# A change to a kernel

A Trainium2 kernel in Tile for eight cores. Each change is traced through the code before it is run; then its result is given, and at the end why.

## The inputs

From the reference program:

~~~python
kernel_name = 'mk_sandwich_d1_jaxref_r8_258cbe'
~~~

The reference program's inputs, by name, type and shape, before any split over the cores:

~~~text
L0_attn_x: bfloat16 [4, 1024, 256]
L0_attn_q_w: bfloat16 [256, 256]
L0_attn_k_w: bfloat16 [256, 256]
L0_attn_v_w: bfloat16 [256, 256]
L0_attn_q_b: bfloat16 [256]
L0_attn_k_b: bfloat16 [256]
L0_attn_v_b: bfloat16 [256]
L0_attn_out_w: bfloat16 [256, 256]
L0_attn_out_b: bfloat16 [256]
L0_ffn_ln1_w: bfloat16 [256]
L0_ffn_ln2_w: bfloat16 [256]
L0_ffn_Wq: bfloat16 [256, 256]
L0_ffn_Wk: bfloat16 [256, 256]
L0_ffn_Wv: bfloat16 [256, 256]
L0_ffn_Wo: bfloat16 [256, 256]
L0_ffn_A: bfloat16 [256, 16]
L0_ffn_B: bfloat16 [16, 1024]
L0_ffn_W_in_base: bfloat16 [1024, 256]
L0_ffn_W_up_base: bfloat16 [1024, 256]
L0_ffn_W_down: bfloat16 [256, 1024]
~~~

## The kernel

This version passes the check below.

~~~python
import numpy as np
import concourse.tile as tile
import concourse.bass as bass
from concourse import mybir
from concourse.libnrt import PhysicalAddress, get_dma_mask_from_physical, logical_to_physical_core_id
F = mybir.ActivationFunctionType
A = mybir.AluOpType
X = mybir.AxisListType
f32, f16, bf16, i32 = mybir.dt.float32, mybir.dt.float16, mybir.dt.bfloat16, mybir.dt.int32
NEG = -1.0e30
MS = 64.0
GROUPS = [list(range(8))]
def input_shard_spec():
    return {"L0_attn_x": (("core_a", "core_b"), None, None)}
def _consts():
    perm = np.zeros((2, 128, 128), np.float16)
    mask = np.zeros((2, 64, 128), np.float32)
    for h in range(2):
        for i in range(64):
            perm[h, 64 * h + i, i] = 1
            perm[h, 64 * (1 - h) + i, 64 + i] = 1
        mask[h, :, :64] = np.where(np.arange(64)[None, :] <= np.arange(64)[:, None], 0.0, NEG)
        mask[h, :, 64:] = 0.0 if h == 1 else NEG
    mask = np.stack([np.tile(m.reshape(2, 32, 128).transpose(1, 0, 2), (4, 1, 1)) for m in mask])
    sel = np.zeros((128, 2, 64), np.float32)
    for p in range(128):
        for b in range(2):
            sel[p, b, 32 * b + p % 32] = 1
    r1 = np.zeros((128, 8, 32), np.float16)
    r2 = np.zeros((128, 8, 32), np.float16)
    fold = np.zeros((128, 128), np.float16)
    for h in range(8):
        for d in range(16):
            r1[h * 16 + d, h, d] = 1
            r2[h * 16 + d, h, d] = 1
            if d < 8:
                r1[h * 16 + d + 8, h, 16 + d] = -1
            else:
                r1[h * 16 + d - 8, h, 16 + d] = 1
    kc = np.zeros((128, 1), np.float32)
    for h in range(4):
        for d in range(16):
            fold[32 * h + d, 32 * h + d] = 1
            fold[32 * h + 16 + d, 32 * h + d] = 1
        kc[32 * h + 16: 32 * h + 18] = -MS
    shn = np.zeros((128, 128), np.float16)
    for h in range(4):
        shn[32 * h:32 * h + 32, 32 * h + 16] = 1.0 / 384
    inv = 1.0 / 10000.0 ** (np.arange(0, 16, 2, dtype=np.float32) / np.float32(16))
    fr = np.arange(1024, dtype=np.float32)[:, None] * inv.astype(np.float32)[None]
    emb = np.concatenate([fr, fr], -1).astype(np.float32)
    cs = np.concatenate([np.cos(emb), np.sin(emb)], -1).T.astype(np.float32)
    rope = np.tile(cs, (4, 1)).reshape(128, 8, 2, 64)
    return perm, mask, sel, r1.reshape(128, 256), r2.reshape(128, 256), fold, shn, kc, np.ascontiguousarray(rope)
def kernel(tc, ins, outs):
    nc = tc.nc
    out = outs[0]
    I = {k: v for k, v in ins.items()}
    PE, ACT, DVE, POOL = nc.tensor, nc.scalar, nc.vector, nc.gpsimd
    perm_n, mask_n, sel_n, r1_n, r2_n, fold_n, shn_n, kc_n, rope_n = _consts()
    perm_d = nc.inline_tensor(perm_n, name="c_perm")
    mask_d = nc.inline_tensor(mask_n, name="c_mask")
    sel_d = nc.inline_tensor(sel_n, name="c_sel")
    r1_d = nc.inline_tensor(r1_n, name="c_r1")
    r2_d = nc.inline_tensor(r2_n, name="c_r2")
    fold_d = nc.inline_tensor(fold_n, name="c_fold")
    shn_d = nc.inline_tensor(shn_n, name="c_shn")
    off_n = np.zeros((128, 1), np.float32)
    off_n[16::32] = -1.5 / 16
    off_d = nc.inline_tensor(off_n, name="c_off")
    kc_d = nc.inline_tensor(kc_n, name="c_kc")
    rope_d = nc.inline_tensor(rope_n, name="c_rope")
    id32_d = nc.inline_tensor(np.eye(128, dtype=np.float32), name="c_id32")
    from contextlib import ExitStack
    with ExitStack() as st:
        cp = st.enter_context(tc.sbuf_pool(name="cp", bufs=1))
        wp = st.enter_context(tc.sbuf_pool(name="wp", bufs=2))
        pp = st.enter_context(tc.sbuf_pool(name="pp", bufs=4))
        sp = st.enter_context(tc.sbuf_pool(name="sp", bufs=4))
        big = st.enter_context(tc.psum_pool(name="big", bufs=2))
        acc = st.enter_context(tc.psum_pool(name="acc", bufs=1))
        fil = st.enter_context(tc.psum_pool(name="fil", bufs=3))
        def C(shape, dt, name, tag=None):
            return cp.tile(shape, dt, name=name, tag=tag or name)
        def BIG(dt=f32, n=1024):
            return big.tile([128, n], dt, name="bg", tag="bg")
        acc_t = acc.tile([128, 2, 256], f32, name="acc_t")
        turn = {"acc": 0}
        def ACC():
            turn["acc"] ^= 1
            return acc_t[:, turn["acc"], :]
        def MIS(dt=f32):
            return fil.tile([128, 512 if dt == f32 else 1024], dt, name="fl", tag="fl")
        def evac(o, i, eng=None):
            if eng == "act":
                nc.scalar.copy(out=o, in_=i)
            else:
                nc.vector.tensor_copy(out=o, in_=i)
        pid = nc.sync.partition_id()
        pid_p = nc.gpsimd.partition_id()
        h = pid % 2
        x_d = I["L0_attn_x"]
        xall = C([128, 8, 256], bf16, "xall")
        xr = x_d[0].rearrange("(s p) d -> p s d", p=128)
        for q in range(4):
            nc.sync.dma_start(out=xall[:, 2 * q:2 * q + 2, :], in_=xr[:, 2 * q:2 * q + 2, :])
        wn = {}
        for nm in ["q", "k", "v", "out"]:
            t = C([128, 2, 256], bf16, "wn_" + nm)
            nc.scalar.dma_start(out=t[:], in_=I[f"L0_attn_{nm}_w"].rearrange("(c p) i -> p c i", p=128))
            wn[nm] = t
        r1 = C([128, 256], f16, "r1"); nc.sync.dma_start(out=r1[:], in_=r1_d[:, :])
        perm = C([128, 128], f16, "perm")
        nc.sync.dma_start(out=perm[:], in_=perm_d[bass.ds(h, 1), :, :].rearrange("a p c -> p (a c)"))
        ident = C([128, 128], f16, "ident"); nc.sync.dma_start(out=ident[:], in_=perm_d[0])
        identb = C([128, 128], bf16, "identb"); nc.vector.tensor_copy(out=identb[:], in_=ident[:])
        rope = C([128, 8, 2, 64], f32, "rope")
        nc.sync.dma_start(out=rope[:, :, 0, :], in_=rope_d[:, :, bass.ds(h, 1), :].rearrange("p s a i -> p s (a i)"))
        nc.sync.dma_start(out=rope[:, :, 1, :], in_=rope_d[:, :, bass.ds(1 - h, 1), :].rearrange("p s a i -> p s (a i)"))
        fold = C([128, 128], f16, "fold"); nc.sync.dma_start(out=fold[:], in_=fold_d[:, :])
        shn = C([128, 128], f16, "shn"); nc.sync.dma_start(out=shn[:], in_=shn_d[:, :])
        mhalf = C([128, 4], f32, "mhalf"); nc.gpsimd.memset(mhalf[:], -0.5)
        off = C([128, 1], f32, "off"); nc.sync.dma_start(out=off[:], in_=off_d[:, :])
        kc = C([128, 1], f32, "kc"); nc.sync.dma_start(out=kc[:], in_=kc_d[:, :])
        bqk = C([128, 2, 2], bf16, "bqk")
        nc.gpsimd.dma_start(out=bqk[:, 0, :], in_=I["L0_attn_q_b"].rearrange("(c p) -> p c", p=128))
        nc.gpsimd.dma_start(out=bqk[:, 1, :], in_=I["L0_attn_k_b"].rearrange("(c p) -> p c", p=128))
        brow = C([1, 2, 256], bf16, "brow")
        nc.gpsimd.dma_start(out=brow[0:1, 0, :], in_=I["L0_attn_v_b"].rearrange("(o d) -> o d", o=1))
        nc.gpsimd.dma_start(out=brow[0:1, 1, :], in_=I["L0_attn_out_b"].rearrange("(o d) -> o d", o=1))
        ones = C([1, 128], bf16, "ones"); nc.gpsimd.memset(ones[:], 1.0)
        id32 = C([128, 128], f32, "id32"); nc.sync.dma_start(out=id32[:], in_=id32_d[:, :])
        xown = C([128, 4, 256], bf16, "xown")
        xh = x_d[0].rearrange("(t s o i) d -> i s t o d", s=2, o=2, i=64)
        for s2 in range(2):
            nc.sync.dma_start(out=xown[64 * s2:64 * s2 + 64, :, :],
                              in_=xh[:, s2, :, bass.ds(h, 1), :].rearrange("i t a d -> i t (a d)"))
        r2 = C([128, 256], f16, "r2"); nc.sync.dma_start(out=r2[:], in_=r2_d[:, :])
        mask = C([128, 2, 128], bf16, "mask")
        nc.gpsimd.dma_start(out=mask[:], in_=mask_d[bass.ds(pid_p % 2, 1), :, :, :].rearrange("a p b c -> p (a b) c"))
        sel = C([128, 2, 64], bf16, "sel"); nc.gpsimd.dma_start(out=sel[:], in_=sel_d[:, :, :])
        for nm in ["Wq", "Wk", "Wv", "Wo"]:
            t = C([128, 2, 256], bf16, "wn_" + nm)
            nc.sync.dma_start(out=t[:], in_=I["L0_ffn_" + nm].rearrange("(c p) i -> p c i", p=128))
            wn[nm] = t
        am = C([128, 2, 16], bf16, "am")
        nc.sync.dma_start(out=am[:], in_=I["L0_ffn_A"].rearrange("(c p) r -> p c r", p=128))
        bm = C([16, 1024], bf16, "bm"); nc.sync.dma_start(out=bm[:], in_=I["L0_ffn_B"][:, :])
        lnw = C([128, 2, 2], bf16, "lnw")
        nc.gpsimd.dma_start(out=lnw[:, 0, :], in_=I["L0_ffn_ln1_w"].rearrange("(c p) -> p c", p=128))
        nc.gpsimd.dma_start(out=lnw[:, 1, :], in_=I["L0_ffn_ln2_w"].rearrange("(c p) -> p c", p=128))
        lnwf = C([128, 2, 2], f32, "lnwf"); nc.gpsimd.tensor_copy(out=lnwf[:], in_=lnw[:])
        win = C([128, 2, 8, 256], bf16, "win")
        for k, nm in enumerate(["W_in_base", "W_up_base"]):
            nc.sync.dma_start(out=win[:, k], in_=I["L0_ffn_" + nm].rearrange("(c p) i -> p c i", p=128))
        wdn = C([128, 2, 1024], bf16, "wdn")
        nc.sync.dma_start(out=wdn[:], in_=I["L0_ffn_W_down"].rearrange("(c p) i -> p c i", p=128))
        CH = ((0, 4), (4, 2), (6, 2))
        aown = [C([128, 2, n, 64], f16, f"aown{c}") for c, (_, n) in enumerate(CH)]
        aoth = [C([128, 2, n, 64], f16, f"aoth{c}") for c, (_, n) in enumerate(CH)]
        gat = [C([128, 8, 256], bf16, f"gat{t}") for t in range(4)]
        for t in gat + aoth:
            nc.gpsimd.memset(t[:], 0.0)
        yout = [C([128, 256], bf16, f"yout{t}") for t in range(4)]
        def rsqrt(y, v):
            n = v.shape[-1]
            b = sp.tile([128, 4], f32, name="rs_b", tag="rs_b")[:, 0:n]
            nc.vector.tensor_scalar(b.bitcast(i32), v.bitcast(i32), 1, None, A.logical_shift_right)
            nc.vector.tensor_scalar(y.bitcast(i32), b.bitcast(i32), -1.0, 1597463007.0, A.mult, A.add)
            for it in range(3):
                nc.vector.tensor_tensor(b, y, y, A.mult)
                nc.vector.scalar_tensor_tensor(b, b, -0.5, v, A.mult, A.mult)
                nc.vector.scalar_tensor_tensor(y, b, 1.5, y, A.add, A.mult)
        def stats(mv, src):
            s6 = sp.tile([128, 6], f32, name="s6", tag="s6")
            nc.vector.bn_stats(s6[:], src)
            nc.vector.bn_aggr(mv, s6[:])
        def wtrans(src, rmat, name, eng, ln=None):
            w = C([128, 2, 512], bf16 if ln is None else f16, name)
            for ic in range(2):
                ps = MIS()
                for oc in range(2):
                    nc.tensor.matmul(ps[:, oc * 256:oc * 256 + 256], src[:, oc, ic * 128:ic * 128 + 128], rmat[:],
                                     start=True, stop=True)
                if ln is None:
                    evac(w[:, ic, :], ps[:, 0:512], eng)
                else:
                    nc.vector.tensor_scalar(w[:, ic, :], ps[:, 0:512], lnwf[:, ln, ic:ic + 1], None, A.mult)
            return w
        def wplain(src, name, eng, ln=None):
            w = C([128, 2, 256], bf16 if ln is None else f16, name)
            ps = MIS(bf16)
            for ic in range(2):
                for oc in range(2):
                    nc.tensor.transpose(ps[:, (ic * 2 + oc) * 128:(ic * 2 + oc + 1) * 128],
                                        src[:, oc, ic * 128:ic * 128 + 128], identb[:])
            if ln is None:
                evac(w[:].rearrange("p a b -> p (a b)"), ps[:, 0:512], eng)
            else:
                for ic in range(2):
                    nc.vector.tensor_scalar(w[:, ic, :], ps[:, ic * 256:ic * 256 + 256], lnwf[:, ln, ic:ic + 1], None,
                                            A.mult)
            return w
        wkT = wtrans(wn["k"], r1, "wkT", "act")
        wqT = wtrans(wn["q"], r1, "wqT", "act")
        bcol = C([128, 2, 4], f32, "bcol")
        ps = MIS()
        for j in range(2):
            for g in range(4):
                nc.tensor.matmul(ps[:, j * 4 + g:j * 4 + g + 1], r1[:, (g % 2) * 128:(g % 2) * 128 + 128],
                                 bqk[:, j, g // 2:g // 2 + 1], start=True, stop=True)
        evac(bcol[:].rearrange("p a b -> p (a b)"), ps[:, 0:8], "act")
        xnT = C([128, 2, 1024], f16, "xnT")
        mv = C([128, 8, 2], f32, "mv")
        rst = C([128, 8], f32, "rst")
        for half in range(2):
            for s in range(4 * half, 4 * half + 4):
                stats(mv[:, s, :], xall[:, s, :])
            hs_ = slice(4 * half, 4 * half + 4)
            va = sp.tile([128, 4], f32, name="va", tag="va")
            nc.vector.tensor_scalar(va[:], mv[:, hs_, 1], 1e-5, None, A.add)
            rsqrt(rst[:, hs_], va[:])
            for s in range(4 * half, 4 * half + 4):
                xn = wp.tile([128, 256], f16, name="xn", tag="xn", bufs=4)
                nc.vector.tensor_scalar(xn[:], xall[:, s, :], mv[:, s, 0:1], rst[:, s:s + 1], A.subtract, A.mult)
                if s % 2 == 0:
                    ps = MIS()
                for c in range(2):
                    nc.tensor.matmul(ps[:, c * 256 + (s % 2) * 128:c * 256 + (s % 2) * 128 + 128],
                                     xn[:, c * 128:c * 128 + 128], perm[:], start=True, stop=True)
                if s % 2 == 1:
                    evac(xnT[:, :, (s - 1) * 128:(s + 1) * 128],
                         ps[:, 0:512].rearrange("p (c t) -> p c t", c=2), "act")
        wvT = wplain(wn["v"], "wvT", "act")
        K1 = C([128, 4, 1024], f16, "K1")
        Q1 = C([128, 4, 512], f16, "Q1")
        V1f = C([128, 8, 288], f16, "V1")
        V1 = V1f[:, :, 0:272].rearrange("p k (h d) -> p k h d", d=17)
        nc.gpsimd.memset(V1f[:, :, 272:288], 0.0)
        nc.gpsimd.memset(V1[:, :, :, 16:17], 1.0)
        xq = xnT[:].rearrange("p c (s o i) -> p c s o i", o=2, i=64)
        def rope_to(dst, ps, bias, tab, shift, eng):
            t = wp.tile([128, 512], f16, name="rt", tag="rt", bufs=3)
            nc.vector.scalar_tensor_tensor(t[:], ps, bias, tab, A.add, A.mult)
            if not shift:
                sq = wp.tile([128, 512], bf16, name="sq", tag="sq")
                nc.gpsimd.tensor_tensor(sq[:], t[:], t[:], A.mult)
            p2 = MIS()[:]
            nc.tensor.matmul(p2, fold[:], t[:], start=True, stop=shift)
            if shift:
                if eng == "act":
                    nc.scalar.activation(dst, p2, F.Identity, bias=kc[:, 0:1])
                else:
                    nc.vector.tensor_scalar(dst, p2, kc[:, 0:1], None, A.add)
            else:
                nc.tensor.matmul(p2, shn[:], sq[:], start=False, stop=True)
                if eng == "act":
                    nc.scalar.activation(dst, p2, F.Identity, bias=off[:, 0:1])
                else:
                    nc.vector.tensor_scalar(dst, p2, off[:, 0:1], None, A.add)
        def projk(g, half, eng=None):
            ps = MIS()
            for c in range(2):
                nc.tensor.matmul(ps[:, 0:512], wkT[:, c, g * 128:g * 128 + 128],
                                 xnT[:, c, half * 512:half * 512 + 512], start=c == 0, stop=c == 1)
            rope_to(K1[:, g, half * 512:half * 512 + 512], ps[:, 0:512], bcol[:, 1, g:g + 1],
                    rope[:].rearrange("p s o i -> p (s o i)")[:, half * 512:half * 512 + 512], True, eng)
        def projq(g, eng=None):
            ps = MIS()
            for c in range(2):
                nc.tensor.matmul(ps[:, 0:512], wqT[:, c, g * 128:g * 128 + 128], xq[:, c, :, 0, :],
                                 start=c == 0, stop=c == 1)
            rope_to(Q1[:, g, :], ps[:, 0:512], bcol[:, 0, g:g + 1], ropeq[:], False, eng)
        ropeq = C([128, 512], f32, "ropeq")
        nc.gpsimd.tensor_copy(out=ropeq[:].rearrange("p (s i) -> p s i", s=8), in_=rope[:, :, 0, :])
        def vproj1(kp, eng=None):
            ps = MIS()
            for k2 in range(2):
                kt = kp * 2 + k2
                for c in range(2):
                    nc.tensor.matmul(ps[:, k2 * 256:k2 * 256 + 256], xnT[:, c, kt * 128:kt * 128 + 128],
                                     wvT[:, c, :], start=c == 0, stop=False)
                nc.tensor.matmul(ps[:, k2 * 256:k2 * 256 + 256], ones[0:1, :], brow[0:1, 0, :],
                                 start=False, stop=True)
            evac(V1[:, kp * 2:kp * 2 + 2, :, 0:16],
                 ps[:, 0:512].rearrange("p (k h d) -> p k h d", k=2, d=16), eng)
        oT1, oT2 = {}, {}
        def warm(bgs, n):
            for i in range(n):
                nc.tensor.matmul(bgs[i % 2][:, 0:512], ident[:], xnT[:, 0, 0:512], start=True, stop=True)
        def attn1_units(cq, g, old=None):
            s0, ns = CH[cq]
            nq = ns * 64
            kpu = 512 // nq
            st_ = {}
            def unit(j):
                pts = []
                def S():
                    if j == 0:
                        st_["ac"] = ACC()
                        if g == 0 and old is None:
                            oT1[cq] = C([128, 4, nq], f32, f"oT1_{cq}")
                    bgs = [BIG(), BIG()]
                    warm(bgs, 1)
                    for k in range(kpu):
                        kt = kpu * j + k
                        for r in range(4):
                            nc.tensor.matmul(bgs[r // 2][:, (r % 2) * 512 + k * nq:(r % 2) * 512 + k * nq + nq],
                                             K1[32 * r:32 * r + 32, g, kt * 128:kt * 128 + 128],
                                             Q1[32 * r:32 * r + 32, g, s0 * 64:s0 * 64 + nq], start=True, stop=True)
                    for bg in bgs:
                        pt = pp.tile([128, 1024], f16, name="p1", tag="p1")
                        nc.scalar.activation(pt[:], bg[:], F.Exp, scale=0.25)
                        pts.append(pt)
                def PV():
                    ac = st_["ac"]
                    for k in range(kpu):
                        kt = kpu * j + k
                        for r in range(4):
                            nc.tensor.matmul(ac[32 * r:32 * r + 32, 0:nq],
                                             V1f[:, kt, 17 * (4 * g + r):17 * (4 * g + r) + 32],
                                             pts[r // 2][:, (r % 2) * 512 + k * nq:(r % 2) * 512 + k * nq + nq],
                                             start=kt == 0, stop=kt == 7)
                    if kt == 7:
                        evac(oT1[cq][:, g, :], ac[:, 0:nq])
                return S, PV
            return [unit(j) for j in range(8 // kpu)]
        def normed(oT, t2, name, flag=None):
            ps = MIS()
            for g in range(4):
                nc.tensor.transpose(ps[:, g * 128:g * 128 + 128], oT[:, g, t2 * 128:t2 * 128 + 128], id32[:])
            p4 = ps[:, 0:512].rearrange("p (h d) -> p h d", d=32)
            if flag is not None:
                c1 = sp.tile([128, 16], f32, name="c1", tag="c1")
                nc.vector.tensor_scalar(c1[:], p4[:, :, 16], 0.01, None, A.is_ge)
                nc.vector.scalar_tensor_tensor(flag, p4[:, :, 16], 60000.0, c1[:], A.is_le, A.mult)
            rc = sp.tile([128, 16], f32, name="rc", tag="rc")
            nc.vector.reciprocal(rc[:], p4[:, :, 16])
            on = wp.tile([128, 256], f16, name="on", tag="on")
            nc.vector.tensor_tensor(on[:].rearrange("p (h d) -> p h d", d=16), p4[:, :, 0:16],
                                    rc[:].unsqueeze(2).to_broadcast([128, 16, 16]), A.mult)
            p2 = MIS(f16)
            for c in range(2):
                nc.tensor.transpose(p2[:, c * 128:c * 128 + 128], on[:, c * 128:c * 128 + 128], ident[:])
            ot = wp.tile([128, 2, 128], f16, name=name, tag=name)
            evac(ot[:].rearrange("p c q -> p (c q)"), p2[:, 0:256])
            return ot
        x1 = C([128, 4, 256], f32, "x1")
        hsn = C([128, 4, 256], f32, "hsn")
        def post1(cq, check=True):
            t0, nt = CH[cq][0] // 2, CH[cq][1] // 2
            P = {}
            def a():
                fl = sp.tile([128, 2, 16], bf16, name="fl", tag="flg") if check else None
                P["ot"] = [normed(oT1[cq], t2, f"ot1{t2}", fl[:, t2, :] if check else None) for t2 in range(nt)]
                if check:
                    ps = MIS()
                    nc.tensor.matmul(ps[0:1, 0:16 * nt], onec[:, 0:1], fl[:, 0:nt, :].rearrange("p t h -> p (t h)"),
                                     start=True, stop=True)
                    cf = sp.tile([1, 1], f32, name="cf", tag="cf")
                    nc.vector.tensor_reduce(cf[:], ps[0:1, 0:16 * nt], X.X, A.add)
                    nc.vector.tensor_copy(out=good[0:1, cq:cq + 1], in_=cf[:])
            def b():
                P["ps"] = MIS()
                P["mv"] = sp.tile([128, 2, 2], f32, name="m1", tag="m1")
                for t2 in range(nt):
                    ps = P["ps"][:, t2 * 256:t2 * 256 + 256]
                    for c in range(2):
                        nc.tensor.matmul(ps, P["ot"][t2][:, c, :], woT[:, c, :], start=c == 0, stop=False)
                    nc.tensor.matmul(ps, ones[0:1, :], brow[0:1, 1, :], start=False, stop=True)
                for t2 in range(nt):
                    stats(P["mv"][:, t2, :], P["ps"][:, t2 * 256:t2 * 256 + 256])
                v = sp.tile([128, 2], f32, name="v1", tag="v1")
                r = sp.tile([128, 2], f32, name="r1", tag="r1")
                nc.vector.tensor_scalar(v[:, 0:nt], P["mv"][:, 0:nt, 1], 1e-5, None, A.add)
                rsqrt(r[:, 0:nt], v[:, 0:nt])
                m2 = sp.tile([128, 2, 2], f32, name="m2", tag="m2")
                for t2 in range(nt):
                    y = wp.tile([128, 256], f32, name="y1", tag="y1")
                    nc.vector.tensor_scalar(y[:], P["ps"][:, t2 * 256:t2 * 256 + 256], P["mv"][:, t2, 0:1],
                                            r[:, t2:t2 + 1], A.subtract, A.mult)
                    nc.vector.tensor_tensor(x1[:, t0 + t2, :], y[:], xown[:, t0 + t2, :], A.add)
                    stats(m2[:, t2, :], x1[:, t0 + t2, :])
                w = sp.tile([128, 2, 2], f32, name="w2", tag="w2")
                q = sp.tile([128, 2, 2], f32, name="q2", tag="q2")
                nc.vector.tensor_scalar(w[:, 0, 0:nt], m2[:, 0:nt, 1], 1e-5, None, A.add)
                nc.vector.tensor_scalar(w[:, 1, 0:nt], m2[:, 0:nt, 1], 1.0 + 1e-6, 1e-11, A.mult, A.add)
                if nt == 1:
                    nc.vector.tensor_copy(out=w[:, :, 1], in_=w[:, :, 0])
                rsqrt(q[:].rearrange("p a t -> p (a t)"), w[:].rearrange("p a t -> p (a t)"))
                P["rr"] = []
                for t2 in range(nt):
                    rr = wp.tile([128, 256], f16, name="rr", tag="rr")
                    nc.vector.tensor_scalar(rr[:], x1[:, t0 + t2, :], m2[:, t2, 0:1], q[:, 1, t2:t2 + 1], A.subtract,
                                            A.mult)
                    P["rr"].append(rr)
                for t2 in range(nt):
                    nc.gpsimd.tensor_scalar(hsn[:, t0 + t2, :], x1[:, t0 + t2, :], m2[:, t2, 0:1], q[:, 0, t2:t2 + 1],
                                            A.subtract, A.mult)
            def c():
                p2 = MIS(f16)
                for t2 in range(nt):
                    for cc_ in range(2):
                        o = cc_ * nt * 128 + t2 * 128
                        nc.tensor.transpose(p2[:, o:o + 128], P["rr"][t2][:, cc_ * 128:cc_ * 128 + 128], ident[:])
                evac(aown[cq][:].rearrange("p c s i -> p (c s i)"), p2[:, 0:256 * nt])
            def d():
                flush()
                rv = nc.values_load(good[0:1, cq:cq + 1], min_val=0, max_val=4096)
                with tc.If(rv < 2048 * nt):
                    redo(cq)
            return [a, b, c] + ([d] if check else [])
        def redo(cq):
            s0, ns = CH[cq]
            for r in range(4):
                nc.sync.dma_start(out=Q1[32 * r + 16:32 * r + 17, :, s0 * 64:(s0 + ns) * 64],
                                  in_=zero[0:1, :, 0:ns * 64])
            for a in range(2):
                for s4 in range(ns):
                    for r in range(4):
                        for b in range(2):
                            max_piece(cq, a, s4, r, b, Q1, K1)
                max_apply(cq, a, Q1)
            for g in range(4):
                for S, PV in attn1_units(cq, g, oT1[cq]):
                    S()
                    PV()
            for f in post1(cq, False):
                f()
        good = C([1, 4], i32, "good")
        zero = C([1, 4, 256], f16, "zero"); nc.gpsimd.memset(zero[:], 0.0)
        onec = C([128, 1], bf16, "onec"); nc.gpsimd.memset(onec[:], 1.0)
        K2 = C([128, 4, 8, 2, 64], f16, "K2")
        Q2 = C([128, 4, 512], f16, "Q2")
        Q2m = C([128, 4, 512], f16, "Q2m")
        Z = [C([128, 2, n, 128], f16, f"Z{c}") for c, (_, n) in enumerate(CH)]
        for z in Z:
            nc.gpsimd.memset(z[:], 0.0)
        M = [C([128, 2, n, 4, 2], f32, f"M{c}") for c, (_, n) in enumerate(CH)]
        def proj2q(cq):
            s0, ns = CH[cq]
            nq = ns * 64
            gn = 512 // nq
            for gp in range(4 // gn):
                ps = MIS()
                for g2 in range(gn):
                    g = gn * gp + g2
                    for c in range(2):
                        nc.tensor.matmul(ps[:, g2 * nq:g2 * nq + nq], wq2T[:, c, g * 128:g * 128 + 128],
                                         aown[cq][:, c].rearrange("p s i -> p (s i)"), start=c == 0, stop=c == 1)
                nc.vector.tensor_copy(out=Q2[:, gn * gp:gn * gp + gn, s0 * 64:s0 * 64 + nq],
                                      in_=ps[:].rearrange("p (g q) -> p g q", g=gn))
        def proj2k(cq, o):
            s0, ns = CH[cq]
            nq = ns * 64
            gn = 512 // nq
            src = (aown, aoth)[o][cq]
            for gp in range(4 // gn):
                ps = MIS()
                for g2 in range(gn):
                    g = gn * gp + g2
                    for c in range(2):
                        nc.tensor.matmul(ps[:, g2 * nq:g2 * nq + nq], wk2T[:, c, g * 128:g * 128 + 128],
                                         src[:, c].rearrange("p s i -> p (s i)"), start=c == 0, stop=c == 1)
                nc.vector.tensor_scalar(K2[:, gn * gp:gn * gp + gn, s0:s0 + ns, o, :],
                                        ps[:].rearrange("p (g s i) -> p g s i", g=gn, i=64), kc[:, 0:1], None, A.add)
        def proj2v(cq):
            s0, ns = CH[cq]
            for kp in range(0, ns, 2):
                ps = MIS()
                for k2 in range(2):
                    for o in range(2):
                        src = (aown, aoth)[o][cq]
                        for c in range(2):
                            nc.tensor.matmul(ps[64 * o:64 * o + 64, k2 * 256:k2 * 256 + 256], src[:, c, kp + k2, :],
                                             wv2T[:, c, :], start=c == 0, stop=c == 1)
                nc.vector.tensor_copy(out=V2[:, s0 + kp:s0 + kp + 2, :, 0:16],
                                      in_=ps[:].rearrange("p (k h d) -> p k h d", k=2, d=16))
        def max_piece(cq, a, s4, r, b, Q=None, K=None):
            s = CH[cq][0] + s4
            n = 512 if Q is not None else min((s + 1) * 128 - b * 512, 512)
            ps = MIS()
            diag = Q is None and s // 4 == b
            for half in range(2):
                g = 2 * a + half
                nc.tensor.matmul(ps[64 * half:64 * half + 64, 0:n],
                                 (Q2 if Q is None else Q)[32 * r:32 * r + 32, g, s * 64:s * 64 + 64],
                                 (K2[32 * r:32 * r + 32, g].rearrange("p s o i -> p (s o i)") if K is None else
                                  K[32 * r:32 * r + 32, g])[:, b * 512:b * 512 + n],
                                 start=True, stop=not diag)
                for q in range(2 if diag else 0):
                    nc.tensor.matmul(ps[64 * half:64 * half + 64, n - 128:n], sel[32 * r:32 * r + 32, q, :],
                                     mask[32 * r:32 * r + 32, q, :], start=False, stop=q == 1)
            nc.vector.tensor_reduce(M[cq][:, a, s4, r, b:b + 1], ps[:, 0:n], X.X, A.max)
        def max_apply(cq, a, Q=None):
            s0, ns = CH[cq]
            nq = ns * 64
            if s0 >= 4 or Q is not None:
                nc.vector.tensor_tensor(M[cq][:, a, :, :, 0], M[cq][:, a, :, :, 0], M[cq][:, a, :, :, 1], A.max)
            zz = Z[cq][:, a].rearrange("p s (r w) -> p s r w", w=32)
            nc.vector.tensor_scalar(M[cq][:, a, :, :, 0], M[cq][:, a, :, :, 0], 1.0 / MS, None, A.mult)
            nc.vector.tensor_copy(out=zz[:, :, :, 16], in_=M[cq][:, a, :, :, 0])
            nc.vector.tensor_tensor(zz[:, :, :, 17], M[cq][:, a, :, :, 0], zz[:, :, :, 16], A.subtract)
            for half in range(2):
                g = 2 * a + half
                ps = MIS()
                for s4 in range(ns):
                    nc.tensor.matmul(ps[:, s4 * 64:s4 * 64 + 64], Z[cq][64 * half:64 * half + 64, a, s4, :],
                                     ident[64 * half:64 * half + 64, 64 * half:64 * half + 64], start=True, stop=True)
                nc.vector.tensor_tensor((Q2m if Q is None else Q)[:, g, s0 * 64:s0 * 64 + nq], ps[:, 0:nq],
                                        (Q2 if Q is None else Q)[:, g, s0 * 64:s0 * 64 + nq], A.add)
        def maxes(cq, a):
            s0, ns = CH[cq]
            fs = [lambda s4=s4, r=r, b=b: max_piece(cq, a, s4, r, b)
                  for s4 in range(ns) for r in range(4) for b in range((s0 + s4) // 4 + 1)]
            return fs + [lambda: max_apply(cq, a)]
        UN = {0: [[0, 1, 3], [2]], 1: [[0, 1, 2, 3], [4, 5]], 2: [[0, 1, 2, 3], [4, 5, 6, 7]]}
        def attn2_units(cq, g):
            s0_, ns = CH[cq]
            last = s0_ + ns
            st_ = {}
            def unit(ui):
                kts = UN[cq][ui]
                offs, tot, pts = [], 0, []
                for kt in kts:
                    s0 = max(kt, s0_)
                    offs.append((kt, tot, s0, (last - s0) * 64))
                    tot += (last - s0) * 64
                def S():
                    if ui == 0:
                        st_["ac"] = ACC()
                        if g == 0:
                            oT2[cq] = C([128, 4, ns * 64], f32, f"oT2_{cq}", f"oT1_{cq}")
                    bgs = [BIG(), BIG()]
                    warm(bgs, 1)
                    for kt, o, s0, n in offs:
                        for r in range(4):
                            nc.tensor.matmul(bgs[r // 2][:, (r % 2) * 512 + o:(r % 2) * 512 + o + n],
                                             K2[32 * r:32 * r + 32, g, kt].rearrange("p o i -> p (o i)"),
                                             Q2m[32 * r:32 * r + 32, g, s0 * 64:s0 * 64 + n],
                                             start=True, stop=kt < s0_)
                        if kt >= s0_:
                            for b in range(2):
                                for r in range(4):
                                    c0 = (r % 2) * 512 + o + 32 * b
                                    nc.tensor.matmul(bgs[r // 2][:, c0:c0 + 32], mask[32 * r:32 * r + 32, b, :],
                                                     sel[32 * r:32 * r + 32, 0, 0:32], start=False, stop=b == 1)
                    for bg in bgs:
                        pt = pp.tile([128, 2, 512], f16, name="p2", tag="p1")
                        nc.scalar.activation(pt[:, :, 0:tot], bg[:].rearrange("p (h c) -> p h c", h=2)[:, :, 0:tot],
                                             F.Exp, scale=0.25)
                        pts.append(pt)
                def PV():
                    ac = st_["ac"]
                    fin = ui == len(UN[cq]) - 1
                    for kt, o, s0, n in offs:
                        c0 = (s0 - s0_) * 64
                        for r in range(4):
                            nc.tensor.matmul(ac[32 * r:32 * r + 32, c0:c0 + n],
                                             V2f[:, kt, 17 * (4 * g + r):17 * (4 * g + r) + 32],
                                             pts[r // 2][:, r % 2, o:o + n], start=kt == 0,
                                             stop=fin and kt == kts[-1])
                    if fin:
                        evac(oT2[cq][:, g, :], ac[:, 0:ns * 64])
                return S, PV
            return [unit(u) for u in range(len(UN[cq]))]
        def ffn(cq):
            s0, ns = CH[cq]
            nq = ns * 64
            nt = nq // 128
            hT = aown[cq]
            S_ = {}
            def hv(c):
                return hT[:, c].rearrange("p s i -> p (s i)")
            def pre():
                S_["ha"] = wp.tile([16, 256], f32, name="ha", tag="ha")
                ps = MIS()
                for c in range(2):
                    nc.tensor.matmul(ps[0:16, 0:nq], am2[:, c, :], hv(c), start=c == 0, stop=c == 1)
                nc.vector.tensor_copy(out=S_["ha"][:, 0:nq], in_=ps[0:16, 0:nq])
            def mod():
                ots = [normed(oT2[cq], t2, f"ot2{t2}") for t2 in range(nt)]
                ps = MIS()
                for t2 in range(nt):
                    for c in range(2):
                        nc.tensor.matmul(ps[0:16, t2 * 128:t2 * 128 + 128], wa[:, c, :], ots[t2][:, c, :],
                                         start=c == 0, stop=c == 1)
                th = wp.tile([16, 256], f32, name="th", tag="th")
                nc.scalar.activation(th[:, 0:nq], ps[0:16, 0:nq], F.Tanh)
                S_["pr"] = wp.tile([16, 256], f16, name="pr", tag="pr")
                nc.vector.tensor_tensor(S_["pr"][:, 0:nq], th[:, 0:nq], S_["ha"][:, 0:nq], A.mult)
                S_["aT"] = wp.tile([128, 8, nq], f16, name="aT", tag=f"aT{nq}", bufs=1)
            fn = 512 // nq
            def gate(fp):
                pk = [MIS(), MIS()]
                for k in range(2):
                    for f2 in range(fn):
                        f = fn * fp + f2
                        o = f2 * nq
                        ps = pk[k]
                        for c in range(2):
                            nc.tensor.matmul(ps[:, o:o + nq], wiT[:, k, c, f * 128:f * 128 + 128], hv(c),
                                             start=c == 0, stop=k == 1 and c == 1)
                        if k == 0:
                            nc.tensor.matmul(ps[:, o:o + nq], bm[:, f * 128:f * 128 + 128], S_["pr"][:, 0:nq],
                                             start=False, stop=True)
                tg = wp.tile([128, 512], f32, name="tg", tag="tg")
                nc.scalar.activation(tg[:], pk[0][:], F.Tanh, scale=0.5)
                nc.vector.scalar_tensor_tensor(tg[:], tg[:], 1.0, pk[0][:], A.add, A.mult)
                nc.vector.tensor_tensor(S_["aT"][:, fn * fp:fn * fp + fn, :].rearrange("p f q -> p (f q)"), tg[:],
                                        pk[1][:], A.mult)
            def down(t2):
                t = s0 // 2 + t2
                ps = MIS()
                for f in range(8):
                    nc.tensor.matmul(ps[:, 0:256], S_["aT"][:, f, t2 * 128:t2 * 128 + 128], wdT[:, f, :],
                                     start=f == 0, stop=f == 7)
                y = wp.tile([128, 256], f32, name="y2", tag="y2")
                nc.vector.tensor_tensor(y[:], ps[:, 0:256], hsn[:, t, :], A.add)
                m3 = sp.tile([128, 2], f32, name="m3", tag="m3")
                stats(m3[:], y[:])
                r4_ = sp.tile([128, 1], f32, name="r4_", tag="r4_")
                v4_ = sp.tile([128, 1], f32, name="v4_", tag="v4_")
                nc.vector.tensor_scalar(v4_[:], m3[:, 1:2], 1e-5, None, A.add)
                rsqrt(r4_[:], v4_[:])
                nc.vector.tensor_scalar(y[:], y[:], m3[:, 0:1], r4_[:], A.subtract, A.mult)
                nc.vector.tensor_tensor(yout[t][:], y[:], x1[:, t, :], A.add)
                gather(t)
                store(t)
            return ([pre, mod] + [lambda fp=fp: gate(fp) for fp in range(8 // fn)] +
                    [lambda t2=t2: down(t2) for t2 in range(nt)])
        cc = st.enter_context(tc.collective(replica_groups=GROUPS,
                                            shared_outs=[t[:] for t in aoth] + [t[:] for t in gat], sems=7))
        def phys(arm, rank):
            lg = arm.logical - arm.logical % 8 + rank
            return logical_to_physical_core_id(lg, arm.node_id_4 & 1, trn_type="TRN2")
        def swap(cq):
            for arm in tc.SwitchCoreId([mybir.EngineType.Pool], n=512):
                me = arm.logical % 8
                dst = phys(arm, me ^ 1)
                pa = PhysicalAddress.from_phys(dst)
                mask_ = get_dma_mask_from_physical(arm.pa.phys, dst)
                cc.remote_dma(aoth[cq][:], aown[cq][:], remote_sem=cc.sems[cq], pid=pa.pnc, routing_id=pa.rid,
                              dma_engine_mask=mask_)
                inc = bin(get_dma_mask_from_physical(dst, arm.pa.phys)).count("1")
                cc.wait_inc(cc.sems[cq], inc, acquire=[aoth[cq][:]])
        def gather(t):
            for arm in tc.SwitchCoreId([mybir.EngineType.Pool], n=512):
                me = arm.logical % 8
                dst = phys(arm, 0)
                pa = PhysicalAddress.from_phys(dst)
                cc.remote_dma(gat[t][:, me, :], yout[t][:], remote_sem=cc.sems[3 + t], pid=pa.pnc,
                              routing_id=pa.rid, dma_engine_mask=get_dma_mask_from_physical(arm.pa.phys, dst))
                if me == 0:
                    inc = sum(bin(get_dma_mask_from_physical(phys(arm, r), dst)).count("1") for r in range(8))
                    cc.wait_inc(cc.sems[3 + t], inc, acquire=[gat[t][:]])
        orr = out.rearrange("b (t s o i) d -> t s i b o d", s=2, o=2, i=64)
        def store(t):
            for s2 in range(2):
                for b in range(4):
                    nc.sync.dma_start(out=orr[t, s2, :, b, :, :], in_=gat[t][64 * s2:64 * s2 + 64, 2 * b:2 * b + 2, :])
        T = {}
        def weave(units, fillers, lead=0):
            n, m = len(units), len(fillers)
            done = 0
            for i, (S, PV) in enumerate(units):
                S()
                if pend:
                    pend.pop()()
                pend.append(PV)
                want = -(-m * (i + 1) // n)
                while done < want:
                    fillers[done]()
                    done += 1
        pend = []
        def flush():
            while pend:
                pend.pop()()
        def w_wo():
            nonlocal woT
            woT = wplain(wn["out"], "woT", None)
        def w_q2():
            nonlocal wq2T
            wq2T = wtrans(wn["Wq"], r2, "wq2T", None, 0)
        def w_k2():
            nonlocal wk2T
            wk2T = wtrans(wn["Wk"], r2, "wk2T", None, 0)
        def w_v2():
            nonlocal wv2T
            wv2T = wplain(wn["Wv"], "wv2T", None, 0)
        def w_a():
            nc.gpsimd.tensor_scalar(am2[:, 0, :], am[:, 0, :], lnwf[:, 1, 0:1], 0.1, A.mult, A.mult)
            nc.gpsimd.tensor_scalar(am2[:, 1, :], am[:, 1, :], lnwf[:, 1, 1:2], 0.1, A.mult, A.mult)
            ps = MIS()
            for c in range(2):
                for oc in range(2):
                    nc.tensor.matmul(ps[:, c * 16:c * 16 + 16], wn["Wo"][:, oc, c * 128:c * 128 + 128], am[:, oc, :],
                                     start=oc == 0, stop=oc == 1)
            evac(wa[:].rearrange("p a b -> p (a b)"), ps[:, 0:32])
        def w_in(k, c):
            ps = MIS(bf16)
            for f in range(8):
                nc.tensor.transpose(ps[:, f * 128:f * 128 + 128], win[:, k, f, c * 128:c * 128 + 128], identb[:])
            nc.vector.tensor_scalar(wiT[:, k, c, :], ps[:, 0:1024], lnwf[:, 1, c:c + 1], None, A.mult)
        def w_dn(c):
            ps = MIS(bf16)
            for f in range(8):
                nc.tensor.transpose(ps[:, f * 128:f * 128 + 128], wdn[:, c, f * 128:f * 128 + 128], identb[:])
            nc.vector.tensor_scalar(wdT[:, :, c * 128:c * 128 + 128], ps[:].rearrange("p (f q) -> p f q", f=8),
                                    0.5, None, A.mult)
        woT = wq2T = wk2T = wv2T = None
        wa = C([128, 2, 16], f16, "wa")
        am2 = C([128, 2, 16], f16, "am2")
        wiT = C([128, 2, 2, 1024], f16, "wiT")
        wdT = C([128, 8, 256], bf16, "wdT")
        V2f = C([128, 8, 288], f16, "V2")
        V2 = V2f[:, :, 0:272].rearrange("p k (h d) -> p k h d", d=17)
        nc.gpsimd.memset(V2f[:, :, 272:288], 0.0)
        nc.gpsimd.memset(V2[:, :, :, 16:17], 1.0)
        projk(0, 0, "act")
        projk(0, 1, "act")
        projq(0, "act")
        def pj(g):
            return [lambda: projk(g, 0), lambda: projk(g, 1), lambda: projq(g)]
        A1 = [[u for g in range(4) for u in attn1_units(c, g)] for c in range(3)]
        A2 = [[u for g in range(4) for u in attn2_units(c, g)] for c in range(3)]
        weave(A1[0][0:4], [lambda kp=kp: vproj1(kp) for kp in range(4)] + pj(1))
        weave(A1[0][4:8], pj(2) + [w_wo])
        weave(A1[0][8:12], pj(3) + [w_q2, w_k2])
        weave(A1[0][12:16], [w_v2, w_a, lambda: w_in(0, 0), lambda: w_in(0, 1)])
        weave(A1[1], post1(0) + [lambda: swap(0), lambda: proj2q(0),
                      lambda: proj2k(0, 0), lambda: proj2k(0, 1), lambda: proj2v(0)])
        weave(A1[2], post1(1) + [lambda: swap(1)] + maxes(0, 0) +
              [lambda: proj2q(1), lambda: proj2k(1, 0), lambda: proj2k(1, 1), lambda: proj2v(1)] + maxes(0, 1))
        flush()
        for f in post1(2):
            f()
        swap(2)
        weave(A2[0], maxes(1, 0) + [lambda: proj2q(2), lambda: proj2k(2, 0), lambda: proj2k(2, 1),
                                    lambda: proj2v(2)] + maxes(1, 1) +
              [lambda: w_in(1, 0), lambda: w_in(1, 1), lambda: w_dn(0), lambda: w_dn(1)])
        weave(A2[1], maxes(2, 0))
        f0 = ffn(0)
        weave(A2[2][0:4], maxes(2, 1) + f0)
        weave(A2[2][4:8], ffn(1))
        flush()
        for f in ffn(2):
            f()
~~~

## The check

Each version is built for the chip and then run in the instruction-level simulator with its race detector on. The run must end, and the outputs must be finite and agree with the reference within bounds. A version can fail by a data race, a semaphore race, a deadlock, NaN or inf, wrong values, a read of memory that it has not written, or a refusal by the build. The simulator fills memory that was never written with NaN and refuses most reads of bytes that still belong to an earlier tile. Tile gives a tile its slot at its first write; tiles of one tag take their slots in the order in which the code first writes them, while other ready work may be reordered; a deadlock over slots is found when the kernel is built. The race detector takes semaphore waits and drains, with what follows from them, as order. Queue order serves between TensorE's matmuls and transposes, except in the row-tile case below; on another engine it does not order a compute instruction's write after an earlier compute instruction's read, whatever the distance. It also counts as data races, when nothing orders them, two engines on one PSUM bank and 32-partition quadrant, reads included; two matmuls from different row tiles of one tiling mode into one bank and quadrant; and two Pool instructions in which different Q7 cores both read or both write the same 16 partitions, the cores being counted from each operand's start partition. A wait on an engine's compute instruction covers its earlier compute instructions. Most reads of SBUF or PSUM bytes last written under another tensor's name are refused, padding included.

## Change 1, to the kernel above

~~~diff
--- before.py
+++ after.py
@@ -159,8 +159,6 @@
         aown = [C([128, 2, n, 64], f16, f"aown{c}") for c, (_, n) in enumerate(CH)]
         aoth = [C([128, 2, n, 64], f16, f"aoth{c}") for c, (_, n) in enumerate(CH)]
         gat = [C([128, 8, 256], bf16, f"gat{t}") for t in range(4)]
-        for t in gat + aoth:
-            nc.gpsimd.memset(t[:], 0.0)
         yout = [C([128, 256], bf16, f"yout{t}") for t in range(4)]
         def rsqrt(y, v):
             n = v.shape[-1]
@@ -244,7 +242,7 @@
             nc.vector.scalar_tensor_tensor(t[:], ps, bias, tab, A.add, A.mult)
             if not shift:
                 sq = wp.tile([128, 512], bf16, name="sq", tag="sq")
-                nc.gpsimd.tensor_tensor(sq[:], t[:], t[:], A.mult)
+                nc.vector.tensor_tensor(sq[:], t[:], t[:], A.mult)
             p2 = MIS()[:]
             nc.tensor.matmul(p2, fold[:], t[:], start=True, stop=shift)
             if shift:
@@ -434,8 +432,6 @@
         Q2 = C([128, 4, 512], f16, "Q2")
         Q2m = C([128, 4, 512], f16, "Q2m")
         Z = [C([128, 2, n, 128], f16, f"Z{c}") for c, (_, n) in enumerate(CH)]
-        for z in Z:
-            nc.gpsimd.memset(z[:], 0.0)
         M = [C([128, 2, n, 4, 2], f32, f"M{c}") for c, (_, n) in enumerate(CH)]
         def proj2q(cq):
             s0, ns = CH[cq]
@@ -629,6 +625,8 @@
                 store(t)
             return ([pre, mod] + [lambda fp=fp: gate(fp) for fp in range(8 // fn)] +
                     [lambda t2=t2: down(t2) for t2 in range(nt)])
+        for t in gat + aoth:
+            nc.gpsimd.memset(t[:], 0.0)
         cc = st.enter_context(tc.collective(replica_groups=GROUPS,
                                             shared_outs=[t[:] for t in aoth] + [t[:] for t in gat], sems=7))
         def phys(arm, rank):
@@ -722,22 +720,29 @@
         projq(0, "act")
         def pj(g):
             return [lambda: projk(g, 0), lambda: projk(g, 1), lambda: projq(g)]
+        for z in Z:
+            nc.gpsimd.memset(z[:], 0.0)
         A1 = [[u for g in range(4) for u in attn1_units(c, g)] for c in range(3)]
         A2 = [[u for g in range(4) for u in attn2_units(c, g)] for c in range(3)]
         weave(A1[0][0:4], [lambda kp=kp: vproj1(kp) for kp in range(4)] + pj(1))
         weave(A1[0][4:8], pj(2) + [w_wo])
         weave(A1[0][8:12], pj(3) + [w_q2, w_k2])
         weave(A1[0][12:16], [w_v2, w_a, lambda: w_in(0, 0), lambda: w_in(0, 1)])
-        weave(A1[1], post1(0) + [lambda: swap(0), lambda: proj2q(0),
-                      lambda: proj2k(0, 0), lambda: proj2k(0, 1), lambda: proj2v(0)])
-        weave(A1[2], post1(1) + [lambda: swap(1)] + maxes(0, 0) +
-              [lambda: proj2q(1), lambda: proj2k(1, 0), lambda: proj2k(1, 1), lambda: proj2v(1)] + maxes(0, 1))
-        flush()
-        for f in post1(2):
-            f()
-        swap(2)
-        weave(A2[0], maxes(1, 0) + [lambda: proj2q(2), lambda: proj2k(2, 0), lambda: proj2k(2, 1),
-                                    lambda: proj2v(2)] + maxes(1, 1) +
+        def p2(cq, which):
+            return {"q": [lambda: proj2q(cq)], "k0": [lambda: proj2k(cq, 0)], "k1": [lambda: proj2k(cq, 1)],
+                    "v": [lambda: proj2v(cq)]}[which]
+        P0, P1, P2 = post1(0), post1(1), post1(2)
+        weave(A1[1][0:6], P0[0:3])
+        P0[3]()
+        weave(A1[1][6:8], [lambda: swap(0)] + p2(0, "q") + p2(0, "k0"))
+        m0 = maxes(0, 0) + maxes(0, 1)
+        weave(A1[2][0:6], P1[0:2] + p2(0, "k1") + p2(0, "v") + P1[2:3] + m0[0:12])
+        P1[3]()
+        weave(A1[2][6:8], [lambda: swap(1)] + m0[12:] + p2(1, "q") + p2(1, "k0"))
+        m1 = maxes(1, 0) + maxes(1, 1)
+        weave(A2[0][0:4], P2[0:1] + p2(1, "k1") + P2[1:2] + p2(1, "v") + P2[2:3] + m1[0:6])
+        P2[3]()
+        weave(A2[0][4:8], [lambda: swap(2)] + p2(2, "q") + p2(2, "k0") + m1[6:] + p2(2, "k1") + p2(2, "v") +
               [lambda: w_in(1, 0), lambda: w_in(1, 1), lambda: w_dn(0), lambda: w_dn(1)])
         weave(A2[1], maxes(2, 0))
         f0 = ffn(0)
~~~

### Trace

1. The diff, hunk by hunk.
 - The `gat + aoth` memsets leave the early setup.
 - `sq` in `rope_to` moves from Pool to VectorE.
 - The `Z` memsets leave their place beside the allocation.
 - The `gat + aoth` memsets return just before `tc.collective(...)`.
 - The `Z` memsets return after `projq(0, "act")`.
 - The weave is rebuilt. A helper `p2` is added, `P0, P1, P2` are made once, each `d` is called between weaves, and projections, swaps and maxes are regrouped. It touches tags `fl`, `bg`, `p1`, the bank of `acc_t`, and `cc.sems[0..2]`.

2. Is every byte of `aoth` and `gat` written before its first read or remote write? `aoth` is first named by `swap` and then read by `proj2k(cq, 1)`; `gat` is first named by `gather`. Nothing between the old and new places names either. `nc.gpsimd.memset(t[:], 0.0)` still precedes `cc = st.enter_context(tc.collective(... shared_outs=...))`, so whatever entry handshake orders peers' writes after local use still has the memsets in front of it. How that handshake is emitted is not printed; the order relative to it is kept.

3. `sq`: `nc.vector.tensor_tensor(sq[:], t[:], t[:], A.mult)` has f16 inputs and a bf16 output, all SBUF from partition 0. The Trainium skill warns of a VectorE instruction whose two SBUF inputs start in different quadrants; here both are the same tile. Its neighbour is the `scalar_tensor_tensor` that writes `t`. The skill also says that the pipeline drain does not make a same-engine read-after-write safe, but Tile tracks that dependency and emits the wait. Legal and ordered.

4. `Z`: who reads it first? `max_apply` does, through `redo` or `maxes`. The earliest trace of either is `P0[3]()`, after all of A1[0]. The memset precedes A1[0]. The matmul reads all 128 columns; columns 16 and 17 of each 32 come from the two VectorE writes, the rest from the memset.

5. Names: does `def p2(cq, which)` collide? `rope_to`, `normed` and `c` each assign their own local `p2`. `m0`, `m1`, `P0` to `P2` shadow nothing that is read elsewhere. `p2(0, "q")` returns a one-entry list whose lambda binds the parameter `cq`.

6. Does `d` fall inside an open accumulation group? `acc_t` is 2 x 256 x 4 = 2048 bytes, one bank, so a `start` in one half clears the bits of the other over the written quadrants. For cq=1, nq=128, kpu=4, giving 2 units per g. `A1[1][0:6]` is g=0,1,2 whole; `flush()` then runs the PV of unit 5, where kt reaches 7 and `evac` follows. For cq=2 the counts are the same. `A2[0]` also has two units per g from `UN[0]`, so `A2[0][0:4]` is g=0,1 whole. At each `d` no group is open, so redo's `start=kt==0` clears no partial sum. Redo calls `ACC()` four times, keeping the alternation's parity.

7. Is `oT1` complete when `a` reads it?
 - First trip of `weave(A1[1][0:6], P0[0:3])`: `S()` of unit 0, then `pend.pop()()` runs the last PV of A1[0], then fillers up to ceil(3*1/6)=1, which is `a`. `oT1[0]` is complete.
 - `weave(A1[2][0:6], ...)` first pops the last PV of A1[1]; `P1[0]` follows.
 - `weave(A2[0][0:4], ...)` first pops the last PV of A1[2], before `P2[0]`. The removed `flush()` is covered by that pop.

8. Chunk 0's second attention: `swap(0)`, q and k0 run in `A1[1][6:8]`; `P0[2]` wrote `aown[0]` and `P0[3]` may rewrite it earlier. Next come k1, v, `P1[2]` and `m0[0:12]`. `maxes(0, a)` has 4*4*1 pieces plus one apply, 17, so `m0` has 34; the first 12 are pieces only and come after k1 in the list. The other 22 run in `A1[2][6:8]`. `A2[0]` therefore finds `Q2m`, `K2` and `V2` for s=0..3 written.

9. Chunk 1: `swap(1)`, q and k0 are traced in `A1[2][6:8]` after `P1[3]()`; k1, v and then `m1[0:6]` in `A2[0][0:4]`; `m1[6:]` in `A2[0][4:8]`. Each `maxes(1, a)` has 2*4*2+1 = 17. Pieces with s=5, b=1 read `K2` to column 6*128, both `o` slots, written by k0 and k1. `A2[1]` comes afterwards.

10. Chunk 2: `P2[2]` writes `aown[2]`, `P2[3]()` closes the redo, then `swap(2)`, q, k0, `m1[6:]`, k1 and v. `maxes(2, 0)` starts in A2[1], after all of them. `A2[2][0:4]` covers g=0,1 and needs only a=0; `maxes(2, 1)` runs there before g=2,3.

11. Does redo(2) now disturb the running A2[0]? It writes `Q1`, `M[2]`, `Z[2]`, `oT1[2]`, `x1`, `hsn` and `aown[2]` for chunk 2. A2[0] uses `K2`, `Q2m`, `V2`, `oT2[0]`. `oT2_0` takes the tag of `oT1_0`, whose last reader, redo(0) included, is before `swap(0)`. `oT2_2` takes `oT1_2` only in A2[2].

12. Slots: could the split of `a`, `b`, `c` by k1 and v hold `fl` tiles? `P["ps"]` is made and finished inside `b`; only SBUF tiles `ot` and `rr` cross. For nt=1 that is one of two slots each. At most two `fl` tiles are needed at once elsewhere (`gate`), against three. `bg` holds two per unit and `p1` two, with nothing pending at an `If`. No cycle appears. SBUF and PSUM totals do not change.

13. Does a peer wait cross? Both cores issue `swap(0)`, `swap(1)`, `swap(2)` in that order on distinct `cc.sems[cq]`; each sends before `cc.wait_inc`. Pool work ahead of a swap, such as `hsn`, needs no later swap.

14. Weighing: the riskiest new access is the peer's write into `aoth` after a later memset, closed by the memset standing before the collective's entry. Next is the mid-stream redo, closed by `flush()` at whole-g boundaries. No fault was found, so the forecast is a pass, with the unseen entry handshake and scheduler as the remainder.

Verdict before the run: it passes the check (chance of passing: 84 in 100).

### Result

The version passed the check.

## Why change 1 passed

A near version failed with a data race:

~~~text
concourse.bass_interp.WorkerRaceCondition: Worker process crashed during simulation: 1 (exit code 1), 3 (exit code 1)
Worker 1 raised bass_rust.RaceCondition: Multi-core race on aoth0_198: prior op issued by core 0, current op issued by core 1 (detected on core 0)
WRITE(aoth0_198) without proper synchronization with prior op WRITE(aoth0_198) which is core 0 Pool instruction #26, but this WRITE is only synchronized with core 0 Pool instructions through #4.
Prior Instruction I-403 :  PL Memset wait:S[DMAHOSTGEN0_88]>=16 out=[dt.float16@aoth0_198_set:[[512, 128], [1, 512]]] mode=Const constant=0  update:S[Pool_88]++1 layer=timed_kernel
[cut]
~~~

From that version to this one:

~~~diff
--- before.py
+++ after.py
@@ -626,4 +626,6 @@
             return ([pre, mod] + [lambda fp=fp: gate(fp) for fp in range(8 // fn)] +
                     [lambda t2=t2: down(t2) for t2 in range(nt)])
+        for t in gat + aoth:
+            nc.gpsimd.memset(t[:], 0.0)
         cc = st.enter_context(tc.collective(replica_groups=GROUPS,
                                             shared_outs=[t[:] for t in aoth] + [t[:] for t in gat], sems=7))
@@ -719,5 +721,5 @@
         def pj(g):
             return [lambda: projk(g, 0), lambda: projk(g, 1), lambda: projq(g)]
-        for z in Z + aoth + gat:
+        for z in Z:
             nc.gpsimd.memset(z[:], 0.0)
         A1 = [[u for g in range(4) for u in attn1_units(c, g)] for c in range(3)]
~~~

The easiest place to break is the moved `nc.gpsimd.memset(t[:], 0.0)` over `gat + aoth`. Other cores write those bytes: `swap` sends `aown[cq]` into the partner's `aoth[cq]`, and `gather` sends `yout[t]` into core 0's `gat[t]`. The receiver's own `cc.wait_inc` does not hold back a sender.

What orders the memset before the peers' writes is its place ahead of `cc = st.enter_context(tc.collective(... shared_outs=...))`.

The near version memset the same tiles after that entry, in `for z in Z + aoth + gat:`. Its message calls core 0's `PL Memset` on `aoth0_198` Pool instruction #26, and says that core 1's write "is only synchronized with core 0 Pool instructions through #4". That write is likely the `cc.remote_dma` of `swap(0)`. The `cc.wait_inc` there covers the receiver's later accesses through `acquire=`, never its earlier memset.

The rule comes from the code, that message and the pass: entering the collective orders before the peers' writes the local writes to its `shared_outs` tiles that are traced before it, and not those traced after it. `Z` may stay late because no peer writes it, and its first use comes after A1[0].

The rebuilt weave also holds. Every `d` calls `flush()` at a whole-g boundary, so `redo` meets no open group in the one bank of `acc_t`.

On a chip. No chip run of this version is shown, and a pass in the simulator leaves that open.

The trace in hindsight. Step 2 decided it and step 14 ranked it first. One wording in step 2 is false: "`aoth` is first named by `swap`", with `gat` by `gather`. Among the calls after the memset, `shared_outs=[t[:] for t in aoth] + [t[:] for t in gat]` names both first.

The other counts hold on recount: 2048 bytes in `acc_t`, 17 entries per `maxes(0, a)` and `maxes(1, a)`, 34 in `m0`, 22 left over, and four `ACC()` calls in `redo`.

Steps 2 and 14 rested on the unprinted entry handshake. The pass and the near version's failure settle, for the checker, that it orders earlier memsets and not later ones.

To carry over. When a local write to a tile listed in a collective's `shared_outs` is moved, check that it still stands before the `tc.collective` entry; a receiver's `wait_inc` does not order its own earlier write before the peer's.
